# A change to a kernel

A Trainium2 kernel in raw Bass. Each change is traced through the code before it is run; then its result is given, and at the end why.

## The inputs

From the reference program:

~~~python
kernel_name = 'mk_flamingo_gated_d1_seqx_r8_6d6b5d'
~~~

The reference program's inputs, by name, type and shape:

~~~text
x: float32 [4, 256, 256]
ctx_1024: float32 [4, 256, 128]
g_xattn: float32 [1]
g_ffn: float32 [1]
L0_xattn_Wq: float32 [128, 128]
L0_xattn_bq: float32 [128]
L0_xattn_Wk: float32 [128, 128]
L0_xattn_bk: float32 [128]
L0_ffn_rw1: float32 [256, 128]
L0_ffn_rw2: float32 [128, 8]
L0_ffn_w1: float32 [8, 256, 1024]
L0_ffn_b1: float32 [8, 1024]
L0_ffn_w2: float32 [8, 1024, 256]
L0_ffn_b2: float32 [8, 256]
~~~

## The kernel

This version passes the check below. Parts that the changes do not touch are left out, as marked.

~~~python
import concourse.bass as bass
from concourse import mybir
from contextlib import ExitStack
P = 128
B, L, D = 4, 256, 256
C = 128
TOK = B * L
T = TOK // P
N_EXP, HID, TOPK = 8, 1024, 2
DC = D // P
HC = HID // P
RH = 128
EPS = 1e-5
BLOCKS = (TOPK * TOK + N_EXP + N_EXP * (P - 1)) // P
SLOTS = 1 << (BLOCKS * P - 1).bit_length()
ROWS_X = 1 + TOK + N_EXP
ZERO_TOKEN = 1 + TOK
SECOND = 2 * TOK
ROWS_Y = SECOND + TOK + 1
SKIP = 8 * TOK
QPE = 4
QUARTERS = QPE * N_EXP
QW = D * HID // P // 2
# ... lines 24 to 29 stand in the diff
C_LT = C_DESC + N_EXP
C_THR = C_LT + N_EXP * (N_EXP + 1)
C_BLK = C_THR + N_EXP
# ... lines 33 to 39 stand in the diff
    ACT = mybir.ActivationFunctionType
    X = mybir.AxisListType.X
    ctx = ExitStack()
    with ctx:
        def sb(name, shape, dt):
            return ctx.enter_context(nc.sbuf_tensor(name, shape, dt))
        def sem(name):
# ... lines 47 to 52 stand in the diff
        w1_hi, w1_lo = [w[:, :, :].rearrange("p (e q) n -> p e q n", q=QPE) for w in (w_hi, w_lo)]
        w2_hi, w2_lo = [w[:, :, :].rearrange("p (e j q) (c n) -> p e j (q c) n", j=2, q=2, n=D) for w in (w_hi, w_lo)]
        stage = sb("stage", [P, RING, QW], F32)
        w1_words = [w[:, :, :].bitcast(mybir.dt.int32).rearrange("p (e q) n -> p e (q n)", q=QPE) for w in (w_hi, w_lo)]
        FETCH_SLOT = QUARTERS % RING
# ... lines 58 to 64 stand in the diff
        cf = sb("cf", [P, T, C], F32)
        cfT = sb("cfT", [P, TOK], F32)
        qT = sb("qT", [P, TOK], F32)
        kT = sb("kT", [P, TOK], F32)
        prob = sb("prob", [P, 2, 2, L], F32)
# ... lines 70 to 75 left out
        lnx_flat = lnx[:, :, :].rearrange("p t n -> p (t n)")
# ... lines 77 to 83 left out
        prob_of = [prob[:, 0, :, :], prob[:, 1, :, :]] + [
            cf_flat[:, 2 * L * u:2 * L * u + 2 * L].rearrange("p (j n) -> p j n", j=2) for u in range(2)]
        b1r_s = sb("b1r_s", [HC * N_EXP, P], F32)
        b1r = b1r_s[:, :]
# ... lines 88 to 94 stand in the diff
        eps = sb("eps", [P, 1], F32)
        pull = sb("pull", [P, T], F32)
        bns = sb("bns", [P, T, 6], F32)
# ... lines 98 to 106 left out
        identb = sb("identb", [P, P], BF16)
        upper16 = sb("upper16", [P, P], F16)
        ones16 = sb("ones16", [P, P], F16)
        iota16 = sb("iota16", [P, P], F16)
# ... lines 111 to 136 left out
        gidx = sb("gidx", [P, BLOCKS], I32)
        yidx = sb("yidx", [P, BLOCKS], I32)
        yt2 = sb("yt2", [P, BLOCKS], F32)
        gcol = sb("gcol", [P, 4], I32)
        ycol = sb("ycol", [P, 2], I32)
        held = sb("held", [P, N_EXP + 4], F32)
        held_v = sb("held_v", [P, 1], F32)
        warm = sb("warm", [P, 3], F32)
        z = sb("z", [P, T], F32)
# ... lines 146 to 152 stand in the diff
        h_hi = cf[:, :, :].rearrange("p t n -> p (t n)").bitcast(F16).rearrange(
            "p (u c n) -> p u c n", u=2, c=HC)
# ... lines 155 to 160 stand in the diff
        scratch = bank[6]
        lg2, sc, dlg2 = [scratch[:, TE * n:TE * n + TE].rearrange("p (t e) -> p t e", t=T) for n in range(3)]
        at = 3 * TE
        pick = scratch[:, at:at + TOPK * T].rearrange("p (k t) -> p k t", k=TOPK)
        slot, r_i = [scratch[:, at + n * TOPK * T:at + (n + 1) * TOPK * T].bitcast(I32) for n in (1, 2)]
        r_f = scratch[:, at + 3 * TOPK * T:at + 4 * TOPK * T]
# ... lines 167 to 172 stand in the diff
        thr = cst[:, C_THR:C_THR + N_EXP]
        eend = cst[:, C_END:C_END + N_EXP]
# ... lines 175 to 180 stand in the diff
        in_router, in_bias = sem("in_router"), sem("in_bias")
        in_w = [sem(f"in_w{r}") for r in range(RING)]
        hi_ready, lo_pool, lo_dve = sem("hi_ready"), sem("lo_pool"), sem("lo_dve")
        v_step = sem("v_step")
        small_ready, zero_ready, zero_sent = sem("small_ready"), sem("zero_ready"), sem("zero_sent")
        filler_ready = sem("filler_ready")
        var_ready, std_ready = sem("var_ready"), sem("std_ready")
        tg_ready = sem("tg_ready")
        tr_w, tr_ctx = sem("tr_w"), sem("tr_ctx")
        wT_ready, ctxT_a, ctxT_v = sem("wT_ready"), sem("ctxT_a"), sem("ctxT_v")
        q_done, k_done, q_ready, k_ready = sem("q_done"), sem("k_done"), sem("q_ready"), sem("k_ready")
        rinv_ready = sem("rinv_ready")
        energy, max_ready, exp_ready, prob_ready = sem("energy"), sem("max_ready"), sem("exp_ready"), sem("prob_ready")
        tr_ln, tr_p, probT_ready = sem("tr_ln"), sem("tr_p"), sem("probT_ready")
        lnT_v, lnT_a = sem("lnT_v"), sem("lnT_a")
        mixed, x2_ready, xn_ready = sem("mixed"), sem("x2_ready"), sem("xn_ready")
        tr_xn, xnT_ready, xnT_v, rh_done, rh_ready, logits = sem("tr_xn"), sem("xnT_ready"), sem("xnT_v"), sem("rh_done"), sem("rh_ready"), sem("logits")
        high_ready, split_ready = sem("high_ready"), sem("split_ready")
        table_sent = [sem("table_sent0"), sem("table_sent1")]
        choice_ready, counted, onehot_ready, rest_ready, codes_done, index_ready, eb_ready = [
            sem(n) for n in ("choice_ready", "counted", "onehot_ready", "rest_ready", "codes_done", "index_ready",
                             "eb_ready")]
        yidx_ready = sem("yidx_ready")
        elg_ready, hh_ready, hi_pool = sem("elg_ready"), sem("hh_ready"), sem("hi_pool")
        w1_fetched = [sem("w1_fetched0"), sem("w1_fetched1")]
        gcol_ready, ycol_ready = sem("gcol_ready"), sem("ycol_ready")
        gathered = [sem(f"gathered{s}") for s in range(4)]
        used_ready = sem("used_ready")
# ... lines 209 to 216 stand in the diff
        def high_done(q):
            mine = [k for k in range(q + 1) if (k in POOL_HIGHS) == (q in POOL_HIGHS)]
            return (hi_pool if q in POOL_HIGHS else hi_ready), len(mine)
# ... lines 220 to 224 left out
        def wait_weights(engine, q):
            for dve in (False, True):
                mine = [k for k in range(q + 1) if by_dve(k) == dve]
                if mine:
                    engine.wait_ge(*low_done(mine[-1]))
        FIRST_DEV, SECOND_DEV = (1, 3), (2, 4, 5, 6)
        JN = BLOCKS // 2
        LEAST = (TOPK * TOK + N_EXP + P - 1) // P
        LEAST_LAST, LEAST_ODD = (LEAST - 1) // 2, LEAST // 2
        def count(engine, col, least, most):
            return engine.value_load(used_i[0:1, col:col + 1], min_val=0, max_val=most - least) + least
        def last_pair(engine):
            return count(engine, 0, LEAST_LAST, JN - 1)
        def odd_blocks(engine):
# ... lines 239 to 244 stand in the diff
            return isinstance(i, int) and i < NS
        def xg_slot(i, u):
            return i % 4 if static(i) else u
# ... lines 248 to 250 left out
        def scattered_by(i, u):
            if static(i):
                return scattered[Y_SLOT[i]], 16 * (i // 4 + 1)
            return scattered[u], 8 * (i - u) - 16
        def slot_free(engine, i, u):
            if not static(i):
                engine.wait_ge(scattered[u], 8 * (i - u) - 32)
            elif i >= 4:
                engine.wait_ge(scattered[Y_SLOT[i]], 16)
# ... lines 260 to 265 left out
        def _(sp):
            sp.dma_start(cst[:, :], consts).then_inc(in_cst, 16)
            sp.dma_start(cf[:, :, :], ctx_in.rearrange("b (p j) c -> p b j c", p=P)).then_inc(in_ctx, 16)
# ... lines 269 to 271 left out
            sp.dma_start(b1r, b1.rearrange("e (c p) -> (e c) p", p=P)).then_inc(in_bias, 16)
            sp.dma_start(rw1_s[:, :, :], rw1.rearrange("(d p) n -> p d n", p=P)).then_inc(in_router, 16)
            sp.dma_start(rw2_s[:, :], rw2).then_inc(in_router, 16)
            for q in range(QUARTERS):
                if q >= RING:
                    sp.wait_ge(*high_done(q - RING))
                    sp.wait_ge(*low_done(q - RING))
                if q == 16:
                    sp.wait_ge(gathered[0], 16)
                e, half = q // QPE, q % 2
                if q % QPE < 2:
                    src = w1[e, P * half:P * half + P, :]
                    dst = stage[:, q % RING, :]
                else:
                    src = w2[e, HID // 2 * half:HID // 2 * (half + 1), :].rearrange("(c p) n -> p c n", p=P)
# ... lines 287 to 293 stand in the diff
                    sp.wait_ge(h_done, 4 * j + 2 * u - 2)
                for h in range(2):
                    sp.dma_start(w1f[:, u, h, :].bitcast(I32).unsqueeze(1),
                                 w1_words[h][:, bass.ds(e, 1), 0:QW]).then_inc(w1_fetched[u], 16)
            sp.wait_ge(eb_ready, 1)
            wait_weights(sp, QUARTERS - 3)
            fetch_w1(JS, 0)
# ... lines 301 to 325 stand in the diff
        @block.gpsimd
        def _(pool):
            wait = pool.wait_ge
            def lows(a, b):
                for q in range(a, b):
                    if by_dve(q):
                        continue
                    wait(*high_done(q))
# ... lines 334 to 337 left out
            def own(a, b):
                for q in range(a, b):
                    wait(in_w[q % RING], 16 * (q // RING + 1))
                    nc.gpsimd.tensor_copy(w_hi[:, q, :], stage[:, q % RING, :]).then_inc(hi_pool, 1)
                    lows(q, q + 1)
            def token_low(b):
                wait(high_ready, b + 1)
                hi_p, lo_p = split[b][:, :, 0:D], split[b][:, :, D:2 * D].bitcast(BF16)
                nc.gpsimd.tensor_tensor(out=lo_p, in0=lnx[:, 2 * b:2 * b + 2, :], in1=hi_p,
                                        op=ALU.subtract).then_inc(split_ready, 1)
            def hold(n):
                nc.gpsimd.tensor_tensor(out=held[:, n:n + 1], in0=cst[:, 0:1], in1=cst[:, 0:1], op=ALU.add)
            def gather(i, u):
# ... lines 351 to 353 left out
                else:
                    nc.gpsimd.tensor_copy(gcol[:, s:s + 1], gidx[:, bass.ds(i, 1)]).then_inc(gcol_ready, 1)
                    wait(gcol_ready, i - NS + 1)
                    hold(NS + 2 + u)
                    rows = gcol[:, s:s + 1]
                nc.gpsimd.indirect_dma_start(
                    out=xg[:, s, :], out_offset=None, in_=x_table,
                    in_offset=bass.IndirectOffsetOnAxis(ap=rows, axis=0)).then_inc(gathered[s], 16)
            def refill(i, u, freed, landed):
                wait(tr_x, freed + 1)
                wait(gathered[xg_slot(i, u)], landed)
                gather(i, u)
            def put(i, u):
                slot_free(pool, i, u)
                if static(i):
                    rows = yidx[:, i:i + 1]
                else:
                    nc.gpsimd.tensor_copy(ycol[:, u:u + 1], yidx[:, bass.ds(i, 1)]).then_inc(ycol_ready, 1)
                    wait(ycol_ready, i - NS + 1)
                    rows = ycol[:, u:u + 1]
                wait(y_ready, i + 1)
                hold(i if static(i) else NS + u)
                nc.gpsimd.indirect_dma_start(
# ... lines 377 to 384 stand in the diff
            lows(8, 10)
            wait(index_ready, 1)
            wait(zero_sent, 32)
            for u in range(2):
                wait(table_sent[u], 32)
# ... lines 390 to 396 left out
            wait(yidx_ready, 1)
# ... lines 398 to 404 left out
            wait(index_ready, 2)
# ... lines 406 to 408 left out
            put(4, 0)
            put(5, 1)
            def pair(j):
                for u in range(2):
# ... lines 413 to 434 stand in the diff
                    nc.scalar.activation(w_hi[:, q, :], stage[:, q % RING, :], ACT.Copy).then_inc(hi_ready, 1)
            act.wait_ge(zero_ready, 1)
            act.dma_start(x_table[0:1, :], zrow[0:1, :]).then_inc(zero_sent, 16)
            act.dma_start(x_table[ZERO_TOKEN:ROWS_X, :], zrow).then_inc(zero_sent, 16)
            nc.scalar.activation(warm[:, 0:1], eps[:, :], ACT.Sqrt)
            act.wait_ge(tr_ctx, 2)
            nc.scalar.activation(cfT[:, 512:1024].rearrange("c (b p j) -> c b j p", b=2, j=2),
                                 bank[2][:, :].rearrange("c (b j p) -> c b j p", b=2, j=2), ACT.Copy).then_inc(ctxT_a, 1)
            def project(h):
                act.wait_ge(q_done, h + 1)
                nc.scalar.activation(qT[:, 512 * h:512 * h + 512], bank[3 + h][:, :], ACT.Identity,
                                     bias=bqk[:, 0:1]).then_inc(q_ready, 1)
                act.wait_ge(k_done, h + 1)
                nc.scalar.activation(kT[:, 512 * h:512 * h + 512], bank[5 + h][:, :], ACT.Identity,
                                     bias=bqk[:, 1:2]).then_inc(k_ready, 1)
# ... lines 450 to 455 left out
            def shares(b):
                act.wait_ge(rinv_ready, b + 1)
                for j in range(2):
                    last = nc.scalar.activation(diag[:, b, j, :], ident, ACT.Copy,
                                                scale=rinv[:, 2 * b + j:2 * b + j + 1])
# ... lines 461 to 547 left out
            def gelu_half(i, u, e, half):
# ... lines 549 to 554 left out
                last.then_inc(gelu_done, 1)
            def hidden_high(i, u, half):
                act.wait_ge(gelu_done, 2 * i + half + 1)
                if half == 0 and i > 1:
                    act.wait_ge(y_done, i - 1)
                nc.scalar.activation(h_hi[:, u, 4 * half:4 * half + 4, :],
                                     bank[(0 if u == 0 else 6) + half][:, :].rearrange("p (c n) -> p c n", n=P),
                                     ACT.Copy).then_inc(hh_ready, 1)
# ... lines 563 to 569 left out
            jl, used = last_pair(act), used_blocks(act)
            def gelus(i, u):
                e = act.value_load(eb[0:1, bass.ds(i, 1)], min_val=0, max_val=N_EXP - 1)
                for half in range(2):
                    gelu_half(i, u, e, half)
            with act.Fori(JS, JN - 1) as j:
                with act.If(j < jl):
# ... lines 577 to 584 stand in the diff
            def step(ins):
                steps[0] += 1
                ins.then_inc(v_step, 1)
                dve.wait_ge(v_step, steps[0])
            def low(q):
                dve.wait_ge(*high_done(q))
                nc.vector.tensor_tensor(out=w_lo[:, q, :], in0=stage[:, q % RING, :], in1=w_hi[:, q, :],
                                        op=ALU.subtract).then_inc(lo_dve, 1)
# ... lines 593 to 595 left out
            nc.vector.memset(cb[:, :], 1.0).then_inc(zero_ready, 1)
# ... lines 597 to 611 left out
            def maxima(b):
                dve.wait_ge(energy, b + 1)
                nc.vector.tensor_reduce(out=nmax[:, 2 * b:2 * b + 2],
                                        in_=bank[e_bank[b]][:, :].rearrange("p (j n) -> p j n", j=2),
                                        axis=X, op=ALU.max, negate=True).then_inc(max_ready, 1)
# ... lines 617 to 715 left out
            nc.vector.tensor_tensor(out=M16[:, T - 1:2 * T - 1, :], in0=E16[:, 0, :, :], in1=second,
                                    op=ALU.add).then_inc(choice_ready, 1)
# ... lines 718 to 727 left out
            with nc.allow_low_precision(reason="whole numbers below 2 ** 12, one of them above 0"):
                step(nc.vector.tensor_reduce(out=slot, in_=sprod.rearrange("p k t e -> p (k t) e"),
                                             axis=X, op=ALU.add))
            step(nc.vector.tensor_scalar(r_i, slot, P - 1, None, ALU.bitwise_and))
            step(nc.vector.tensor_copy(r_f, r_i))
# ... lines 733 to 739 stand in the diff
                                        in1=r_f[:, k:k + FOUR].unsqueeze(2).broadcast_to(kf),
                                        op=ALU.is_equal).then_inc(onehot_ready, 1)
            dve.wait_ge(codes_done, 1)
            first = bank[0][:, 0:N_EXP]
            step(nc.vector.tensor_copy(code[:, 0:N_EXP], first))
            nc.vector.scalar_tensor_tensor(out=gidx[:, 0:N_EXP], in0=code[:, 0:N_EXP], scalar=-1.0, in1=first,
                                           op0=ALU.mult, op1=ALU.max).then_inc(index_ready, 1)
# ... lines 747 to 757 left out
            def counts_of_choices():
                nc.vector.tensor_reduce(out=tot[:, :, :],
                                        in_=bank[5][:, 0:P].rearrange("p (k t e) -> p k e t", k=TOPK, t=T),
                                        axis=X, op=ALU.add).then_inc(yidx_ready, 1)
# ... lines 762 to 775 left out
            def rest_of_blocks(spare):
# ... lines 777 to 789 left out
                with nc.allow_low_precision(reason="whole numbers below 2 ** 12, one of them above 0"):
                    step(nc.vector.tensor_reduce(out=rslot, in_=rprod.rearrange("p k t e -> p (k t) e"),
                                                 axis=X, op=ALU.add))
# ... lines 793 to 809 left out
            def used_counts(spare):
# ... lines 811 to 813 left out
                used = ((0, P + LEAST_LAST * 2 * P, 2 * P), (1, LEAST_ODD * 2 * P, 2 * P), (2, LEAST * P, P))
# ... lines 815 to 844 left out
            def hidden_split(i, u, half):
                if half == 0:
                    dve.wait_ge(y_done, i - 1)
                dve.wait_ge(gelu_done, 2 * i + half + 1)
                nc.vector.tensor_copy(h_hi[:, u, 4 * half:4 * half + 4, :], hidden_of(u, half)).then_inc(hh_ready, 1)
                hidden_low(i, u, half)
            def y_copy(i, u):
                dve.wait_ge(y_done, i + 1)
                slot_free(dve, i, u)
                nc.vector.tensor_copy(ysb[:, y_slot(i, u), :], bank[4 + u][:, 0:D]).then_inc(y_ready, 1)
            wp2 = wprod.rearrange("p k t e -> p k (t e)")
            def weights_of_choices():
                dve.wait_ge(elg_ready, 1)
                step(nc.vector.tensor_reduce(out=z[:, :], in_=elg[:, :, :], axis=X, op=ALU.add))
                step(nc.vector.reciprocal(z[:, :], z[:, :]))
                step(nc.vector.tensor_tensor(out=wp2, in0=e2,
                                             in1=elg[:, :, :].rearrange("p t e -> p (t e)").unsqueeze(1).broadcast_to(kte),
                                             op=ALU.mult))
                step(nc.vector.tensor_reduce(out=wk[:, :, :], in_=wprod, axis=X, op=ALU.add))
                step(nc.vector.scalar_tensor_tensor(out=wk[:, :, :], in0=wk[:, :, :], scalar=tg[:, 1:2],
                                                    in1=z[:, :].unsqueeze(1).broadcast_to([P, TOPK, T]),
                                                    op0=ALU.mult, op1=ALU.mult))
            def constant_weights(k):
                if k == 0:
                    step(nc.vector.tensor_scalar(act_f[:, :, :], tot[:, :, :], 0.0, None, ALU.is_gt))
                step(nc.vector.tensor_tensor(out=dcat[:, k, :, :], in0=e_bc(act_f[:, k, :]), in1=E16[:, k, :, :],
                                             op=ALU.subtract))
                step(nc.vector.tensor_tensor(out=dcat[:, k, :, :], in0=dcat[:, k, :, :], in1=t_bc(wk[:, k, :]),
                                             op=ALU.mult))
                step(nc.vector.tensor_tensor(out=wprod[:, k, :, :], in0=e_bc(act_f[:, k, :]), in1=t_bc(wk[:, k, :]),
                                             op=ALU.mult))
            def constant_sum():
                nc.vector.tensor_tensor(out=cat[:, :, 0:N_EXP], in0=dcat[:, 0, :, :], in1=dcat[:, 1, :, :], op=ALU.add)
                nc.vector.scalar_tensor_tensor(out=cat[:, :, 2 * N_EXP:CAT], in0=mv[:, :, 0:1], scalar=-1.0,
# ... lines 879 to 884 stand in the diff
            nc.vector.tensor_copy(b1T[:, :], bank[7][:, 0:HC * N_EXP])
            low(10)
            low(11)
# ... lines 888 to 893 left out
            behind = {0: (17,), 2: (21,), 3: (24,), 5: (28, 29), 6: (31,)}
            for i in range(NS - 1):
# ... lines 896 to 906 left out
                elif i == 4:
                    experts_of_blocks(aside[u])
                    used_counts(aside[u])
                for q in behind.get(i, ()):
# ... lines 911 to 917 stand in the diff
                else:
                    hidden_split(i - 1, 1, 1)
# ... lines 920 to 968 stand in the diff
            e_bank = [1, 2, 0, 7]
            def keep_busy(n, b, data):
                for _ in range(n):
                    mm(bank[b][:, :], data[:, 0:P], data, start=True, stop=True)
# ... lines 973 to 984 left out
            def project(h):
# ... lines 986 to 990 left out
                mm(bank[3 + h][:, :], wqkT[:, 0, :], cfT[:, 512 * h:512 * h + 512], start=True, stop=True).then_inc(q_done, 1)
# ... lines 992 to 1164 left out
            for i in range(NS):
                u = i % 2
                wait_weights(pe, QPE * i + 1)
                for c in range(HC):
# ... lines 1169 to 1171 left out
                    if i:
# ... lines 1173 to 1179 left out
                        elif i == NS - 1 and c == 3:
                            pe.wait_ge(used_ready, 1)
                            jl = last_pair(pe)
                        elif i == NS - 1 and c == 5:
                            used = used_blocks(pe)
# ... lines 1185 to 1198 left out
            def pair(j):
                i = 2 * j
                eb_ = first_half(j)
                load_experts(j + 1)
                for c in range(HC):
                    up(i + 1, 1, None, c)
                    if c == 3:
                        tokens_tr(i + 2, 0)
                    down(i, 0, eb_, c)
            wait_weights(pe, QUARTERS - 1)
            with pe.Fori(JS, JN - 1) as j:
# ... lines 1210 to 1245 stand in the diff
    import numpy as np
    c = np.zeros((P, C_ALL), np.float32)
    p = np.arange(P)
# ... lines 1249 to 1258 left out
    c[:, C_BLK:C_BLK + BLOCKS] = P * np.arange(BLOCKS)
    t = np.arange(T)
    token = 1 + L * (t // 2)[None, :] + 2 * p[:, None] + (t % 2)[None, :]
# ... lines 1262 to 1267 stand in the diff
    import concourse.bacc as _bacc
    from concourse import mybir as _mybir
# ... lines 1270 to 1283 left out
~~~

## The check

Each version is built for the chip and then run in the instruction-level simulator with its race detector on. The run must end, and the outputs must be finite and agree with the reference within bounds. A version can fail by a data race, a semaphore race, a deadlock, NaN or inf, wrong values, a read of memory that it has not written, or a refusal by the build. The simulator fills memory that was never written with NaN and refuses most reads of bytes that still belong to an earlier tile. The race detector takes semaphore waits and drains, with what follows from them, as order. Queue order serves between TensorE's matmuls and transposes, except in the row-tile case below; on another engine it does not order a compute instruction's write after an earlier compute instruction's read, whatever the distance. It also counts as data races, when nothing orders them, two engines on one PSUM bank and 32-partition quadrant, reads included; two matmuls from different row tiles of one tiling mode into one bank and quadrant; and two Pool instructions in which different Q7 cores both read or both write the same 16 partitions, the cores being counted from each operand's start partition. A wait on an engine's compute instruction covers its earlier compute instructions. Most reads of SBUF or PSUM bytes last written under another tensor's name are refused, padding included.

## Change 1, to the kernel above

~~~diff
--- before.py
+++ after.py
@@ -24,6 +24,8 @@
 RING = 6
 PIECE = 256
 CAT = 2 * N_EXP + 1
+PARTS_A, PARTS_B = (0, 0, 0, 1, 1, 2), (0, 1, 2, 0, 1, 0)
+KCAT = len(PARTS_A) * CAT
 BIG = 1e30
 C_ID, C_UP, C_IOTA = 0, P, 2 * P
 C_DESC = 3 * P
@@ -33,7 +35,9 @@
 C_TOK = C_BLK + BLOCKS
 C_DUM = C_TOK + TOPK * T
 C_END = C_DUM + N_EXP
-C_ALL = C_END + N_EXP
+C_TILE = C_END + N_EXP
+C_PART = C_TILE + T
+C_ALL = C_PART + 3
 def flamingo_moe_kernel(nc, x, ctx_in, g_x, g_f, Wq, bq, Wk, bk, rw1, rw2, w1, b1, w2, b2, consts, out):
     F32, F16, BF16, I32 = mybir.dt.float32, mybir.dt.float16, mybir.dt.bfloat16, mybir.dt.int32
     ALU = mybir.AluOpType
@@ -47,6 +51,7 @@
             return ctx.enter_context(nc.semaphore(name))
         x_table = nc.dram_tensor("x_table", [ROWS_X, 2 * D], F16, kind="Internal").ap()
         y_table = nc.dram_tensor("y_table", [ROWS_Y, D], F32, kind="Internal").ap()
+        w_table = nc.dram_tensor("w_table", [ROWS_Y, 1], F32, kind="Internal").ap()
         w_hi = sb("w_hi", [P, QUARTERS, QW], F16)
         w_lo = sb("w_lo", [P, QUARTERS, QW], BF16)
         filler = w_hi[:, QUARTERS - 1, 0:512]
@@ -58,7 +63,8 @@
         w1f = stage[:, FETCH_SLOT:FETCH_SLOT + 4, :].rearrange("p (u h) n -> p u h n", u=2)
         w1f_hi = [w1f[:, u, 0, :].bitcast(F16).rearrange("p (d n) -> p d n", d=DC) for u in range(2)]
         w1f_lo = [w1f[:, u, 1, :].bitcast(BF16).rearrange("p (d n) -> p d n", d=DC) for u in range(2)]
-        y_in = stage[:, :, :].rearrange("p a (b n) -> p (a b) n", n=D)
+        y_in = stage[:, 0:2, :].rearrange("p a (b n) -> p (a b) n", n=D)
+        y_in2 = w_hi[:, 0:QPE, :].rearrange("p a n -> p (a n)").bitcast(F32).rearrange("p (t n) -> p t n", n=D)
         cst = sb("cst", [P, C_ALL], F32)
         xs = sb("xs", [P, T, D], F32)
         lnx = sb("lnx", [P, T, D], F32)
@@ -88,7 +94,7 @@
         rw1_s = sb("rw1_s", [P, DC, RH], F32)
         rw2_s = sb("rw2_s", [P, N_EXP], F32)
         b1T = sb("b1T", [P, HC * N_EXP], F32)
-        cb = sb("cb", [CAT, D], F32)
+        cb = sb("cb", [KCAT, D], F32)
         bqk = sb("bqk", [P, 2], F32)
         gate = sb("gate", [P, 2], F32)
         tg = sb("tg", [P, 2], F32)
@@ -146,7 +152,16 @@
         wk = sb("wk", [P, TOPK, T], F32)
         act_f = sb("act_f", [P, TOPK, N_EXP], F32)
         cat = sb("cat", [P, T, CAT], F32)
-        catT = kT[0:CAT, :]
+        catT = kT[:, 0:4 * P].bitcast(BF16)[0:KCAT, :]
+        cb_rest, cat_rest = qT[0:KCAT, 0:D], qT[:, 0:T * CAT].rearrange("p (t e) -> p t e", t=T)
+        cb_parts = [qT[0:KCAT, D + P * n:D + P * n + P].bitcast(BF16) for n in range(3)]
+        cb_split = qT[0:KCAT, D + 3 * P:D + 4 * P].bitcast(BF16)
+        cat_split = lnx_flat[:, 4 * D:4 * D + T * KCAT // 2].bitcast(BF16).rearrange("p (t e) -> p t e", t=T)
+        zeros = lnx_flat[:, 7 * D:8 * D]
+        owner = prob[:, :, :, :].rearrange("p a b n -> p (a b n)").bitcast(F16).rearrange("p (u t n) -> p u t n", u=2, t=T)
+        last_token = sb("last_token", [P, 2], F32)
+        last_row = sb("last_row", [P, 2], I32)
+        w_slot = sb("w_slot", [P, 2], F32)
         xg = probT[:, :, :, :].rearrange("p a b n -> p (a b n)").bitcast(F16).rearrange(
             "p (u n) -> p u n", u=4)
         xT = cfT[:, 0:2 * D].bitcast(F16).rearrange("p (u n) -> p u n", u=2)
@@ -155,6 +170,8 @@
         h_lo = lnT[:, :, :, :].rearrange("p a b n -> p (a b n)").bitcast(BF16).rearrange(
             "p (u c n) -> p u c n", u=2, c=HC)
         ysb = lnx_flat[:, 0:4 * D].rearrange("p (u n) -> p u n", u=4)
+        yw_hi = [ysb[:, 2 + u, 0:P].bitcast(F16) for u in range(2)]
+        yw_lo = [ysb[:, 2 + u, P:D].bitcast(BF16) for u in range(2)]
         bank = [ctx.enter_context(nc.psum_tensor(f"bank{i}", [P, 512], F32)) for i in range(8)]
         tokens_p = bank[1][:, L:L + T]
         dlg = bank[3][:, 0:TE].rearrange("p (t e) -> p t e", t=T)
@@ -167,6 +184,7 @@
         second = scratch[:, 4 * TE:5 * TE].rearrange("p (t e) -> p t e", t=T)
         sprod = scratch[:, 6 * TE:8 * TE].rearrange("p (k t e) -> p k t e", k=TOPK, t=T)
         aside = [bank[2 + u][:, 2 * P:4 * P] for u in range(2)]
+        tile_of = [aside[1 - u][:, 0:T] for u in range(2)]
         ident = cst[:, C_ID:C_ID + P]
         desc = cst[:, C_DESC:C_DESC + N_EXP]
         lt = cst[:, C_LT:C_LT + N_EXP * (N_EXP + 1)].rearrange("p (a b) -> p a b", a=N_EXP)
@@ -175,6 +193,8 @@
         iota_b = cst[:, C_BLK:C_BLK + BLOCKS]
         tokp1 = cst[:, C_TOK:C_TOK + TOPK * T].rearrange("p (k t) -> p k t", k=TOPK)
         dcode = cst[:, C_DUM:C_DUM + N_EXP]
+        tile_base = cst[:, C_TILE:C_TILE + T]
+        in_part = [cst[0:KCAT, C_PART + n:C_PART + n + 1] for n in range(3)]
         in_cst, in_ctx, in_wqk, in_bqk, in_gate = [
             sem(n) for n in ("in_cst", "in_ctx", "in_wqk", "in_bqk", "in_gate")]
         in_x = [sem("in_x0"), sem("in_x1")]
@@ -209,8 +229,13 @@
         scattered = [sem(f"scattered{s}") for s in range(4)]
         tr_x, xT_ready, h_done, gelu_done, h_ready, y_done, y_ready = [
             sem(n) for n in ("tr_x", "xT_ready", "h_done", "gelu_done", "h_ready", "y_done", "y_ready")]
-        tr_cat, catT_ready, cat_ready, in_cb, const_done, out_ready, out_sent = [
-            sem(n) for n in ("tr_cat", "catT_ready", "cat_ready", "in_cb", "const_done", "out_ready", "out_sent")]
+        tr_cat, catT_ready, cat_ready, cat_split_ready, cb_ready, in_cb, out_ready, out_sent = [
+            sem(n) for n in ("tr_cat", "catT_ready", "cat_ready", "cat_split_ready", "cb_ready", "in_cb", "out_ready",
+                             "out_sent")]
+        weights_sent, row_ready, zeros_ready, zeros_sent, in_w_slot, owner_ready = [
+            sem(n) for n in ("weights_sent", "row_ready", "zeros_ready", "zeros_sent", "in_w_slot", "owner_ready")]
+        high_y, low_y = [[sem(f"{n}_y{u}") for u in range(2)] for n in ("high", "low")]
+        first_scaled, first_added, all_added = sem("first_scaled"), sem("first_added"), sem("all_added")
         in_y = [[sem(f"in_y{k}_{q}") for q in range(T // 2)] for k in range(TOPK)]
         DVE_QUARTERS = (6, 7, 10, 11, 12, 13, 15, 17, 18, 19, 21, 22, 24, 25, 26, 28, 29, 30, 31)
         POOL_HIGHS = (0, 1, 2, 3, 4, 5)
@@ -239,6 +264,8 @@
             return count(engine, 1, LEAST_ODD, JN)
         def used_blocks(engine):
             return count(engine, 2, LEAST, BLOCKS)
+        OUT_BANK = (2, 3, 6, 7)
+        FOUR = 4
         NS = N_EXP
         JS = NS // 2
         def static(i):
@@ -287,7 +314,8 @@
                     dst = stage[:, q % RING, :].rearrange("p (c n) -> p c n", n=D)
                 sp.dma_start(dst, src).then_inc(in_w[q % RING], 16)
             sp.wait_ge(zero_ready, 2)
-            sp.dma_start(cb[N_EXP:2 * N_EXP, :], b2).then_inc(in_cb, 16)
+            for g in range(len(PARTS_B)):
+                sp.dma_start(cb[CAT * g + N_EXP:CAT * g + 2 * N_EXP, :], b2).then_inc(in_cb, 16)
             def fetch_w1(j, u):
                 e = sp.value_load(eb[0:1, bass.ds(2 * j + u, 1)], min_val=0, max_val=N_EXP - 1)
                 if not isinstance(j, int) or j > JS:
@@ -301,25 +329,30 @@
             fetch_w1(JS, 1)
             sp.wait_ge(used_ready, 1)
             jl, odd = last_pair(sp), odd_blocks(sp)
-            with sp.Fori(JS + 1, JN - 1) as j:
+            for j in (JS + 1, JS + 2):
+                for u in range(2):
+                    fetch_w1(j, u)
+            for i in range(JS, NS):
+                sp.wait_ge(*scattered_by(i, i % 2))
+            for g in range(len(PARTS_B)):
+                sp.dma_start(cb[CAT * g:CAT * g + N_EXP, :],
+                             y_table[ZERO_TOKEN:ZERO_TOKEN + N_EXP, :]).then_inc(in_cb, 16)
+            with sp.Fori(JS + 3, JN - 1) as j:
                 with sp.If(j < jl):
                     for u in range(2):
                         fetch_w1(j, u)
             for u in range(2):
                 fetch_w1(jl, u)
-            for i in range(JS, NS):
-                sp.wait_ge(*scattered_by(i, i % 2))
-            sp.dma_start(cb[0:N_EXP, :], y_table[ZERO_TOKEN:ZERO_TOKEN + N_EXP, :]).then_inc(in_cb, 16)
-            sp.wait_ge(scattered[0], 16 * jl - 16)
-            sp.wait_ge(scattered[1], 16 * odd - 32)
+            wait_weights(sp, QUARTERS - 1)
+            sp.wait_ge(zeros_sent, 32)
+            sp.wait_ge(scattered[0], 16 * jl - 32)
+            sp.wait_ge(scattered[1], 16 * odd - 48)
+            for k, q in ((0, 0), (0, 1), (1, 0), (0, 2), (1, 1), (0, 3), (1, 2), (1, 3)):
+                r0 = 1 + k * SECOND + 2 * q * P
+                sp.dma_start((y_in, y_in2)[k][:, 2 * q:2 * q + 2, :],
+                             y_table[r0:r0 + 2 * P, :].rearrange("(p t) n -> p t n", p=P)).then_inc(in_y[k][q], 16)
             for q in range(T // 2):
-                for k in range(TOPK):
-                    r0 = 1 + k * SECOND + 2 * q * P
-                    sp.dma_start(y_in[:, k * T + 2 * q:k * T + 2 * q + 2, :],
-                                 y_table[r0:r0 + 2 * P, :].rearrange("(p t) n -> p t n", p=P)
-                                 ).then_inc(in_y[k][q], 16)
-            for q in range(T // 2):
-                sp.wait_ge(out_ready, 2 * q + 2)
+                sp.wait_ge(out_ready, q + 1)
                 sp.dma_start(out.rearrange("b (p j) n -> p b j n", p=P)[:, q, :, :],
                              y_in[:, 2 * q:2 * q + 2, :]).then_inc(out_sent, 16)
             sp.wait_ge(out_sent, 16 * (T // 2))
@@ -377,8 +410,8 @@
                     out=y_table, out_offset=bass.IndirectOffsetOnAxis(ap=rows, axis=0),
                     in_=ysb[:, y_slot(i, u), :], in_offset=None, bounds_check=ROWS_Y - 1,
                     oob_is_err=False).then_inc(scattered[y_slot(i, u)], 16)
-            nc.gpsimd.dma_start(gate[:, 0:1], g_x.rearrange("(o a) -> o a", a=1).broadcast_to([P, 1])).then_inc(in_gate, 16)
-            nc.gpsimd.dma_start(gate[:, 1:2], g_f.rearrange("(o a) -> o a", a=1).broadcast_to([P, 1])).then_inc(in_gate, 16)
+            nc.gpsimd.dma_start(bqk[:, 0:1], bq.rearrange("(p a) -> p a", a=1)).then_inc(in_bqk, 16)
+            nc.gpsimd.dma_start(bqk[:, 1:2], bk.rearrange("(p a) -> p a", a=1)).then_inc(in_bqk, 16)
             own(0, 6)
             for b in range(4):
                 token_low(b)
@@ -413,22 +446,51 @@
                     refill(2 * j + 2 + u, u, 2 * j + u, 16 * (j - 1))
                     put(2 * j - 2 + u, u)
             pool.wait_ge(used_ready, 1)
-            jl, used = last_pair(pool), used_blocks(pool)
+            jl, odd, used = last_pair(pool), odd_blocks(pool), used_blocks(pool)
             pair(JS)
-            with pool.Fori(JS + 1, JN - 1) as j:
+            nc.gpsimd.memset(zeros, 0.0).then_inc(zeros_ready, 1)
+            nc.gpsimd.memset(w_slot[:, :], 0.0).then_inc(zeros_ready, 1)
+            for u, b in ((0, 2 * jl), (1, 2 * odd - 1)):
+                nc.gpsimd.tensor_copy(last_row[:, u:u + 1], yidx[:, bass.ds(b, 1)]).then_inc(row_ready, 1)
+            pair(JS + 1)
+            wait(zeros_ready, 2)
+            nc.gpsimd.dma_start(w_table[0:1, :], zeros[0:1, 0:1]).then_inc(weights_sent, 16)
+            nc.gpsimd.dma_start(w_table[1 + TOK:1 + SECOND, :].rearrange("(p j) o -> p (j o)", p=P),
+                                zeros[:, 0:TOK // P]).then_inc(weights_sent, 16)
+            wait(cat_ready, 1)
+            for k in range(TOPK):
+                nc.gpsimd.dma_start(w_table[1 + k * SECOND:1 + k * SECOND + TOK, :].rearrange(
+                    "(b p j) o -> p b (j o)", b=B, j=2), wk[:, k, :].rearrange("p (b j) -> p b j", b=B)).then_inc(
+                        weights_sent, 16)
+            pair(JS + 2)
+            wait(weights_sent, 64)
+            wait(row_ready, 2)
+            for u in range(2):
+                nc.gpsimd.indirect_dma_start(
+                    out=w_slot[:, u:u + 1], out_offset=None, in_=w_table,
+                    in_offset=bass.IndirectOffsetOnAxis(ap=last_row[:, u:u + 1], axis=0), bounds_check=ROWS_Y - 1,
+                    oob_is_err=False).then_inc(in_w_slot, 16)
+            pair(JS + 3)
+            for u in range(2):
+                nc.gpsimd.indirect_dma_start(
+                    out=y_table, out_offset=bass.IndirectOffsetOnAxis(ap=last_row[:, u:u + 1], axis=0),
+                    in_=zeros, in_offset=None, bounds_check=ROWS_Y - 1, oob_is_err=False).then_inc(zeros_sent, 16)
+            with pool.Fori(JS + 4, JN - 1) as j:
                 with pool.If(j < jl):
                     pair(j)
-            for u in range(2):
-                put(2 * jl - 2 + u, u)
-            put(2 * jl, 0)
+            put(2 * jl - 2, 0)
             with pool.If(2 * jl + 1 < used):
-                put(2 * jl + 1, 1)
+                put(2 * jl - 1, 1)
+            for q in range(T // 2):
+                wait(first_scaled, q + 1)
+                nc.gpsimd.tensor_tensor(out=y_in[:, 2 * q:2 * q + 2, :], in0=y_in[:, 2 * q:2 * q + 2, :],
+                                        in1=xs[:, 2 * q:2 * q + 2, :], op=ALU.add).then_inc(first_added, 1)
         @block.scalar
         def _(act):
             act.dma_start(wqk[:, 0, :], Wq).then_inc(in_wqk, 16)
             act.dma_start(wqk[:, 1, :], Wk).then_inc(in_wqk, 16)
-            act.dma_start(bqk[:, 0:1], bq.rearrange("(p a) -> p a", a=1)).then_inc(in_bqk, 16)
-            act.dma_start(bqk[:, 1:2], bk.rearrange("(p a) -> p a", a=1)).then_inc(in_bqk, 16)
+            act.dma_start(gate[:, 0:1], g_x.rearrange("(o a) -> o a", a=1).broadcast_to([P, 1])).then_inc(in_gate, 16)
+            act.dma_start(gate[:, 1:2], g_f.rearrange("(o a) -> o a", a=1).broadcast_to([P, 1])).then_inc(in_gate, 16)
             def high(a, b):
                 for q in range(a, b):
                     act.wait_ge(in_w[q % RING], 16 * (q // RING + 1))
@@ -577,8 +639,36 @@
                     for u in range(2):
                         gelus(2 * j + u, u)
             gelus(2 * jl, 0)
+            def catT_copies():
+                act.wait_ge(tr_cat, 1)
+                for h in range(2):
+                    nc.scalar.activation(catT[:, 4 * P * h:4 * P * (h + 1)], aside[h].bitcast(BF16)[0:KCAT, :],
+                                         ACT.Copy).then_inc(catT_ready, 1)
+            def high_of_y(i, u):
+                act.wait_ge(y_done, i + 1)
+                act.wait_ge(in_w_slot, 32)
+                act.wait_ge(scattered[2 + u], 32)
+                nc.scalar.activation(yw_hi[u], bank[4 + u][:, 0:D], ACT.Copy, scale=w_slot[:, u:u + 1]).then_inc(high_y[u], 1)
+            def scale_first(q):
+                act.wait_ge(in_y[0][q], 16)
+                for t in (2 * q, 2 * q + 1):
+                    last = nc.scalar.activation(y_in[:, t, :], y_in[:, t, :], ACT.Copy, scale=wk[:, 0, t:t + 1])
+                last.then_inc(first_scaled, 1)
             with act.If(2 * jl + 1 < used):
                 gelus(2 * jl + 1, 1)
+                catT_copies()
+                high_of_y(2 * jl, 0)
+                scale_first(0)
+                high_of_y(2 * jl + 1, 1)
+                scale_first(1)
+            with act.Else():
+                catT_copies()
+                high_of_y(2 * jl - 1, 1)
+                scale_first(0)
+                scale_first(1)
+                high_of_y(2 * jl, 0)
+            for q in range(2, T // 2):
+                scale_first(q)
         @block.vector
         def _(dve):
             steps = [0]
@@ -733,7 +823,6 @@
             nc.vector.scalar_tensor_tensor(out=oh_first.rearrange("p k t e -> p k (t e)"), in0=rank2, scalar=float(P),
                                            in1=Etok[:, :, :, :].rearrange("p k t e -> p k (t e)"),
                                            op0=ALU.is_lt, op1=ALU.mult)
-            FOUR = 4
             kf = [P, FOUR, P]
             for k in range(0, TOPK * T, FOUR):
                 nc.vector.tensor_tensor(out=ohr[:, k:k + FOUR, :], in0=iota16[:, :].unsqueeze(1).broadcast_to(kf),
@@ -879,6 +968,35 @@
                                                in1=pull[:, :].unsqueeze(2), op0=ALU.mult, op1=ALU.mult)
                 nc.vector.tensor_tensor(out=cat[:, :, N_EXP:2 * N_EXP], in0=wprod[:, 0, :, :], in1=wprod[:, 1, :, :],
                                         op=ALU.add).then_inc(cat_ready, 1)
+            def cat_parts():
+                dve.wait_ge(cat_ready, 1)
+                part = [cat_split[:, :, CAT * g:CAT * (g + 1)] for g in range(len(PARTS_A))]
+                step(nc.vector.tensor_copy(part[0], cat[:, :, :]))
+                step(nc.vector.tensor_tensor(out=cat_rest, in0=cat[:, :, :], in1=part[0], op=ALU.subtract))
+                step(nc.vector.tensor_copy(part[3], cat_rest))
+                nc.vector.tensor_tensor(out=part[5], in0=cat_rest, in1=part[3], op=ALU.subtract).then_inc(cat_split_ready, 1)
+                nc.vector.tensor_copy(part[1], part[0]).then_inc(cat_split_ready, 1)
+                nc.vector.tensor_copy(part[2], part[0]).then_inc(cat_split_ready, 1)
+                nc.vector.tensor_copy(part[4], part[3]).then_inc(cat_split_ready, 1)
+            def constant_parts():
+                dve.wait_ge(in_cb, 16 * 2 * len(PARTS_B))
+                step(nc.vector.tensor_copy(cb_parts[0], cb[:, :]))
+                step(nc.vector.tensor_tensor(out=cb_rest, in0=cb[:, :], in1=cb_parts[0], op=ALU.subtract))
+                step(nc.vector.tensor_copy(cb_parts[1], cb_rest))
+                step(nc.vector.tensor_tensor(out=cb_parts[2], in0=cb_rest, in1=cb_parts[1], op=ALU.subtract))
+            def constant_choice():
+                step(nc.vector.tensor_scalar(cb_split, cb_parts[0], in_part[0], None, ALU.mult))
+                step(nc.vector.scalar_tensor_tensor(out=cb_split, in0=cb_parts[1], scalar=in_part[1], in1=cb_split,
+                                                    op0=ALU.mult, op1=ALU.add))
+                nc.vector.scalar_tensor_tensor(out=cb_split, in0=cb_parts[2], scalar=in_part[2], in1=cb_split,
+                                               op0=ALU.mult, op1=ALU.add).then_inc(cb_ready, 1)
+            def owners(u, b):
+                step(nc.vector.tensor_copy(last_token[:, u:u + 1], gidx[:, bass.ds(b, 1)]))
+                step(nc.vector.tensor_scalar(tile_of[u], tile_base, last_token[:, u:u + 1], 0.5, ALU.add, ALU.mult))
+                for t in range(0, T, FOUR):
+                    nc.vector.tensor_tensor(out=owner[:, u, t:t + FOUR, :], in0=iota16[:, :].unsqueeze(1).broadcast_to(kf),
+                                            in1=tile_of[u][:, t:t + FOUR].unsqueeze(2).broadcast_to(kf),
+                                            op=ALU.is_equal).then_inc(owner_ready, 1)
             scatter_rows(0, N_EXP, first, scratch[:, 0:N_EXP])
             counts_of_choices()
             dve.wait_ge(tr_w, 2)
@@ -911,7 +1029,7 @@
                     low(q)
                 hidden_low(i + 1, 1 - u, 0)
                 y_copy(i, u)
-            def pair(j):
+            def pair(j, between=(), behind=()):
                 i = 2 * j
                 if isinstance(j, int) and j == JS:
                     hidden_low(i - 1, 1, 1)
@@ -920,49 +1038,58 @@
                 xT_copy(i + 1, 1)
                 hidden_split(i, 0, 0)
                 y_copy(i - 1, 1)
+                for work in between:
+                    work()
                 hidden_split(i, 0, 1)
                 xT_copy(i + 2, 0)
                 hidden_split(i + 1, 1, 0)
                 y_copy(i, 0)
-            pair(JS)
-            weights_of_choices()
-            constant_weights(0)
-            pair(JS + 1)
-            constant_weights(1)
-            constant_sum()
+                for work in behind:
+                    work()
+            pair(JS, behind=(weights_of_choices,))
             dve.wait_ge(used_ready, 1)
-            jl, used = last_pair(dve), used_blocks(dve)
-            with dve.Fori(JS + 2, JN - 1) as j:
+            jl, odd, used = last_pair(dve), odd_blocks(dve), used_blocks(dve)
+            pair(JS + 1, (lambda: constant_weights(0), lambda: constant_weights(1)), (constant_sum, cat_parts))
+            pair(JS + 2, (lambda: owners(0, 2 * jl),), (lambda: owners(1, 2 * odd - 1),))
+            pair(JS + 3, (constant_parts,), (constant_choice,))
+            with dve.Fori(JS + 4, JN - 1) as j:
                 with dve.If(j < jl):
                     pair(j)
+            def low_of_y(u):
+                dve.wait_ge(high_y[u], 1)
+                nc.vector.scalar_tensor_tensor(out=yw_lo[u], in0=bank[4 + u][:, 0:D], scalar=w_slot[:, u:u + 1], in1=yw_hi[u],
+                                               op0=ALU.mult, op1=ALU.subtract).then_inc(low_y[u], 1)
+            def add_second(q):
+                dve.wait_ge(first_added, q + 1)
+                dve.wait_ge(in_y[1][q], 16)
+                for t in (2 * q, 2 * q + 1):
+                    last = nc.vector.scalar_tensor_tensor(out=y_in[:, t, :], in0=y_in2[:, t, :], scalar=wk[:, 1, t:t + 1],
+                                                          in1=y_in[:, t, :], op0=ALU.mult, op1=ALU.add)
+                step(last)
             hidden_split(2 * jl - 1, 1, 1)
             xT_copy(2 * jl + 1, 1)
             hidden_split(2 * jl, 0, 0)
-            y_copy(2 * jl - 1, 1)
-            hidden_split(2 * jl, 0, 1)
             with dve.If(2 * jl + 1 < used):
+                y_copy(2 * jl - 1, 1)
+                hidden_split(2 * jl, 0, 1)
                 hidden_split(2 * jl + 1, 1, 0)
-            y_copy(2 * jl, 0)
-            with dve.If(2 * jl + 1 < used):
+                low_of_y(0)
                 hidden_split(2 * jl + 1, 1, 1)
-                y_copy(2 * jl + 1, 1)
-            dve.wait_ge(tr_cat, 1)
-            for half in range(2):
-                nc.vector.tensor_copy(catT[:, 512 * half:512 * half + 512],
-                                      bank[half][0:CAT, :]).then_inc(catT_ready, 1)
+                add_second(0)
+                low_of_y(1)
+                add_second(1)
+            with dve.Else():
+                hidden_split(2 * jl, 0, 1)
+                low_of_y(1)
+                add_second(0)
+                add_second(1)
+                low_of_y(0)
+            for q in range(2, T // 2):
+                add_second(q)
             for q in range(T // 2):
-                dve.wait_ge(in_y[0][q], 16)
-                dve.wait_ge(const_done, q + 1)
-                for t in (2 * q, 2 * q + 1):
-                    last = nc.vector.scalar_tensor_tensor(
-                        out=y_in[:, t, :], in0=y_in[:, t, :], scalar=wk[:, 0, t:t + 1],
-                        in1=bank[(2, 3, 6, 7)[q]][:, (t % 2) * D:(t % 2 + 1) * D], op0=ALU.mult, op1=ALU.add)
-                step(last)
-                dve.wait_ge(in_y[1][q], 16)
-                for t in (2 * q, 2 * q + 1):
-                    nc.vector.scalar_tensor_tensor(
-                        out=y_in[:, t, :], in0=y_in[:, T + t, :], scalar=wk[:, 1, t:t + 1],
-                        in1=y_in[:, t, :], op0=ALU.mult, op1=ALU.add).then_inc(out_ready, 1)
+                dve.wait_ge(all_added, q + 1)
+                nc.vector.tensor_tensor(out=y_in[:, 2 * q:2 * q + 2, :], in0=bank[OUT_BANK[q]][:, :].rearrange(
+                    "p (t n) -> p t n", t=2), in1=y_in[:, 2 * q:2 * q + 2, :], op=ALU.add).then_inc(out_ready, 1)
         @block.tensor
         def _(pe):
             mm, tr = nc.tensor.matmul, nc.tensor.transpose
@@ -1210,36 +1337,51 @@
                 with pe.If(j < jl):
                     pair(j)
             eb_ = first_half(jl)
-            def residual_to(q):
-                mm(bank[(2, 3, 6, 7)[q]][:, :], ident, xs[:, 2 * q:2 * q + 2, :].rearrange("p t n -> p (t n)"),
-                   start=True, stop=False)
+            pe.wait_ge(cat_split_ready, 4)
+            pe.wait_ge(xT_ready, 2 * jl + 2)
+            for t in range(T):
+                last = tr(aside[t // 4].bitcast(BF16)[0:KCAT, P * (t % 4):P * (t % 4) + P], cat_split[:, t, :], identb[:, :])
+            last.then_inc(tr_cat, 1)
+            def constants_of(q):
+                for t in (2 * q, 2 * q + 1):
+                    mm(bank[OUT_BANK[q]][:, (t % 2) * D:(t % 2 + 1) * D], catT[:, P * t:P * t + P], cb_split,
+                       start=(t % 2 == 0), stop=False)
+            def owned_by(u, final):
+                pe.wait_ge(high_y[u], 1)
+                pe.wait_ge(low_y[u], 1)
+                for t in range(T):
+                    o = bank[OUT_BANK[t // 2]][:, (t % 2) * D:(t % 2 + 1) * D]
+                    mm(o, owner[:, u, t, :], yw_hi[u], start=False, stop=False)
+                    last = mm(o, owner[:, u, t, :], yw_lo[u], start=False, stop=final)
+                    if final and t % 2:
+                        last.then_inc(all_added, 1)
+            def first_constants():
+                pe.wait_ge(cb_ready, 1)
+                pe.wait_ge(catT_ready, 2)
+                constants_of(0)
+                constants_of(1)
             with pe.If(2 * jl + 1 < used):
                 for c in range(HC):
                     up(2 * jl + 1, 1, None, c)
                     down(2 * jl, 0, eb_, c)
                 el = pe.value_load(eb[0:1, bass.ds(2 * jl + 1, 1)], min_val=0, max_val=N_EXP - 1)
-                residual_to(0)
+                first_constants()
                 for c in range(HC):
                     down(2 * jl + 1, 1, el, c)
+                constants_of(2)
+                constants_of(3)
+                pe.wait_ge(owner_ready, 2 * T // FOUR)
+                owned_by(0, False)
+                owned_by(1, True)
             with pe.Else():
-                residual_to(0)
+                first_constants()
                 for c in range(HC):
                     down(2 * jl, 0, eb_, c)
-            pe.wait_ge(gelu_done, 2 * used)
-            pe.wait_ge(xT_ready, 2 * jl + 2)
-            pe.wait_ge(cat_ready, 1)
-            for t in range(T):
-                last = tr(bank[t // 4][0:CAT, P * (t % 4):P * (t % 4) + P], cat[:, t, :], ident)
-            last.then_inc(tr_cat, 1)
-            for q in range(1, T // 2):
-                residual_to(q)
-            pe.wait_ge(catT_ready, 2)
-            pe.wait_ge(in_cb, 32)
-            for t in range(T):
-                last = mm(bank[(2, 3, 6, 7)[t // 2]][:, (t % 2) * D:(t % 2 + 1) * D], catT[:, P * t:P * t + P],
-                          cb[:, :], start=False, stop=(t % 2 == 1))
-                if t % 2:
-                    last.then_inc(const_done, 1)
+                constants_of(2)
+                constants_of(3)
+                pe.wait_ge(owner_ready, 2 * T // FOUR)
+                owned_by(1, False)
+                owned_by(0, True)
 _INS = ['x', 'ctx_1024', 'g_xattn', 'g_ffn', 'L0_xattn_Wq', 'L0_xattn_bq', 'L0_xattn_Wk', 'L0_xattn_bk',
         'L0_ffn_rw1', 'L0_ffn_rw2', 'L0_ffn_w1', 'L0_ffn_b1', 'L0_ffn_w2', 'L0_ffn_b2']
 def shape_constants():
@@ -1262,6 +1404,9 @@
     c[:, C_TOK:C_TOK + TOPK * T] = np.concatenate([token, -token], axis=1)
     c[e, C_DUM + e] = ZERO_TOKEN + e
     c[:, C_END:C_END + N_EXP] = P
+    c[:, C_TILE:C_TILE + T] = -(1 + L * (t // 2) + t % 2)[None, :]
+    for g, part in enumerate(PARTS_B):
+        c[CAT * g:CAT * (g + 1), C_PART + part] = 1
     return c
 def kernel(**inputs):
     import numpy as _np
~~~

### Trace

1. Hunks in order.
   - Constants: `PARTS_A`, `PARTS_B`, `KCAT` = 6·17 = 102, columns `C_TILE` and `C_PART`.
   - New DRAM table `w_table`; `y_in` shrinks to `stage[:, 0:2]`, and `y_in2` lies on `w_hi[:, 0:4]`.
   - `cb` grows to 102 rows. `catT` becomes a bf16 view of `kT`; the cb and cat parts lie on `qT`, `cat_split` and `zeros` on `lnx`, `owner` on `prob`. `last_token`, `last_row` and `w_slot` are new.
   - `yw_hi` and `yw_lo` use ysb slots 2 and 3; `tile_of` uses banks 3 and 2.
   - Semaphores: `const_done` goes; `cat_split_ready`, `cb_ready`, `weights_sent`, `zeros_sent`, `in_w_slot`, `owner_ready`, `high_y`, `low_y`, `first_scaled`, `first_added`, `all_added` and others come.
   - SP: six copies of b2 and of the constant rows, static fetches for j = 5 and 6, new thresholds, reordered `in_y`.
   - Pool: swaps the bqk and gate loads, builds `w_table`, gathers weights, scatters zeros, adds `xs`.
   - ACT: copies catT, makes the high part of y, scales the first choice, in If and Else.
   - DVE: splits, owners, `low_of_y`, `add_second` in If and Else, final add.
   - PE: transposes into `aside`, constants, one-hot matmuls. Host constants are filled.

2. Sizes. BLOCKS = 3072/128 = 24, JN = 12, LEAST = 2183//128 = 17, LEAST_LAST = 8. So jl is at least 8, and static pairs 4 to 7 always exist. `cat_split` takes 8·102/2 = 408 words from 1024 to 1432, below `zeros` at 1792. `owner` needs 2·8·128 = 2048 f16, which is exactly `prob`. `y_in2` takes 4·1024 f16 = 2048 words... the slice holds 4·1024 elements per partition only if QW is 1024 f16 values; that deserves a recount.

3. Recount for step 2. QW = 256·1024/128/2 = 1024, so `w_hi[:, 0:4]` is 4096 f16 = 2048 fp32 = 8·256. The view fits. `y_in` is 2·1024 fp32 = 8·256 and also fits.

4. Do the scatter thresholds match with the last two blocks unscattered? Slot 0 gets two static scatters plus even blocks 8 to 2jl−2: 32 + 16(jl−4) = 16jl−32, as written. Slot 1 gets odd blocks 9 to 2·odd−3: 32 + 16(odd−5) = 16·odd−48, as written. `put(2 * jl - 1, 1)` is issued only when block 2jl+1 exists, where odd = jl+1; the counts agree. `in_cb` reaches 12·16 = 192, the value awaited.

5. Is `w_table` fully written before the gather? Row 0, rows 1+TOK to 1+2·TOK, and the two choices cover ROWS_Y. Four DMAs make 64, and `wait(weights_sent, 64)` closes it. `w_slot` is zeroed first, with `wait(zeros_ready, 2)` in between, so skipped rows stay 0.

6. Does `tile_of` collide with PE transposes in banks 2 and 3? `owners(0)` writes bank 3 after `xT_copy(i + 1, 1)` and before `hidden_split(i, 0, 1)`, whose result the later `down` pieces consume; the transpose of block i+3 comes after those. `owners(1)` writes bank 2 after `xT_copy(i + 2, 0)`, before the next pair's splits. The wait lines of `down` are left out; on the printed order this looks sound. The values are right: (token − base)/2 = p for the owning tile, and half-integers or values outside 0 to 127 elsewhere.

7. PSUM groups. `constants_of` uses start=True on even t, clearing the bank's bits; odd t then overwrites its clear columns, as the Trainium skill's PSUM page states for `first_mm`. With final=False the `owned_by` matmuls accumulate. `all_added` has four increments in the code, one per bank.

8. ysb slots 2 and 3: `act.wait_ge(scattered[2 + u], 32)` covers both static scatters of each. The DVE low part follows `high_y[u]`, so the two engines never read bank 4+u together.

9. Now the DVE tail and its counter. The helper is
   `steps[0] += 1`, `ins.then_inc(v_step, 1)`, `dve.wait_ge(v_step, steps[0])`.
   `steps` is a Python list, advanced while the code is built; `v_step` is advanced only by instructions that run. `add_second` ends in `step(last)`. Before this change no printed step stood inside a runtime branch: the old tail called `step(last)` in the plain `for q` loop, after the Ifs.

10. Run it by hand with N = `steps[0]` at entry to the branch.
    - If branch at build: `add_second(0)` waits for N+1, `add_second(1)` for N+2.
    - Else branch at build, continuing the same list: `add_second(0)` waits for N+3, `add_second(1)` for N+4.
    - After both: `add_second(2)` waits for N+5, `add_second(3)` for N+6.

11. Runtime, even number of blocks (If taken). v_step goes N+1, N+2, and both waits pass. `add_second(2)` raises it to N+3 and then waits for N+5. Nothing else increments `v_step` but DVE instructions behind that wait, so DVE stops for ever.

12. Runtime, odd number of blocks (Else taken). `add_second(0)` raises v_step to N+1 and waits for N+3. DVE stops there, before `low_of_y(0)`; PE then stops in `owned_by(0, True)` on `low_y[0]`.

13. Could something restore the count? The branch bodies are printed whole: neither saves nor resets `steps[0]`, and the If body has no padding increments. `pair` in the dynamic Fori adds none either, since its `between` and `behind` are empty there. In the taken-If case `out_ready` is never raised, as its instructions sit after `add_second(3)`; SP then waits on `out_ready` without end.

14. Remaining places, briefly. The `y_in2` write overlies expert 0's weights while the last two blocks may still read weights. The addresses are dynamic, and only an assignment of a last block to expert 0 would meet it; with blocks past the eighth presumably in expert order, that is unlikely (`experts_of_blocks` is left out). `cat_rest` and `cb_rest` share `qT`, with later `step` waits between the read and the rewrite.

15. Weighing. The possible race in step 14 depends on the routing; the step count fails on either branch and every schedule. The forecast is a hang in the tail of the Vector engine, with a `v_step` threshold two above what can be reached.

Verdict before the run: it deadlocks (chance of passing: 3 in 100).

### Result

The version deadlocked.

~~~text
DeadlockException: Deadlock detected!
simulate(): machine quiescent with 37 timeline(s) still parked — deadlock:
  core 0 I-2407: parked on SemWait { wait: SyncWait { sync_type: semaphore, id: 118, ant_name: Some("v_step"), wait_mode: sem_ge_imm, wait_value: Some(86), wait_reg: None }, receive_overhead_ns: 11 }
  core 0 I-4367: parked on SemWait { wait: SyncWait { sync_type: semaphore, id: 205, ant_name: Some("low_y0"), wait_mode: sem_ge_imm, wait_value: Some(1), wait_reg: None }, receive_overhead_ns: 29 }
~~~

## Why change 1 failed

Another version passed the same check. Against the failing version (the hunks that bear on the fault; 3 others are left out):

~~~diff
--- before.py
+++ after.py
@@ -235,7 +236,8 @@
         weights_sent, row_ready, zeros_ready, zeros_sent, in_w_slot, owner_ready = [
             sem(n) for n in ("weights_sent", "row_ready", "zeros_ready", "zeros_sent", "in_w_slot", "owner_ready")]
         high_y, low_y = [[sem(f"{n}_y{u}") for u in range(2)] for n in ("high", "low")]
-        first_scaled, first_added, all_added = sem("first_scaled"), sem("first_added"), sem("all_added")
+        first_scaled, first_added, both_added, all_added = [
+            sem(n) for n in ("first_scaled", "first_added", "both_added", "all_added")]
         in_y = [[sem(f"in_y{k}_{q}") for q in range(T // 2)] for k in range(TOPK)]
         DVE_QUARTERS = (6, 7, 10, 11, 12, 13, 15, 17, 18, 19, 21, 22, 24, 25, 26, 28, 29, 30, 31)
         POOL_HIGHS = (0, 1, 2, 3, 4, 5)
@@ -1065,7 +1068,7 @@
                 for t in (2 * q, 2 * q + 1):
                     last = nc.vector.scalar_tensor_tensor(out=y_in[:, t, :], in0=y_in2[:, t, :], scalar=wk[:, 1, t:t + 1],
                                                           in1=y_in[:, t, :], op0=ALU.mult, op1=ALU.add)
-                step(last)
+                last.then_inc(both_added, 1)
             hidden_split(2 * jl - 1, 1, 1)
             xT_copy(2 * jl + 1, 1)
             hidden_split(2 * jl, 0, 0)
@@ -1087,6 +1090,7 @@
             for q in range(2, T // 2):
                 add_second(q)
             for q in range(T // 2):
+                dve.wait_ge(both_added, q + 1)
                 dve.wait_ge(all_added, q + 1)
                 nc.vector.tensor_tensor(out=y_in[:, 2 * q:2 * q + 2, :], in0=bank[OUT_BANK[q]][:, :].rearrange(
                     "p (t n) -> p t n", t=2), in1=y_in[:, 2 * q:2 * q + 2, :], op=ALU.add).then_inc(out_ready, 1)
~~~

The cause is `step(last)` inside `add_second`, which is called within `with dve.If(2 * jl + 1 < used):` and again within `with dve.Else():`. `steps[0]` is a Python count that grows in both bodies while the program is built. `v_step` grows only in the body that runs.

With N the count on entry, the If body waits for N+1 and N+2, the Else body for N+3 and N+4, and the loop after them for N+5 and N+6. The parked `low_y0` points to the Else path. On the If path `low_of_y(0)` precedes every `add_second`. On the Else path it follows two of them, and PE sits in `owned_by(0, True)`. There `add_second(0)` raises `v_step` to N+1 and waits for N+3, likely the printed 86, so N would be 83. On the If path DVE could not pass `add_second(2)` (not run).

The repair declares `both_added`, replaces the step with `last.then_inc(both_added, 1)`, and adds `dve.wait_ge(both_added, q + 1)` before the final add. Either path raises it four times, so this cures the count and keeps the order.

The deciding rule comes from the code: the threshold counts both branches, the semaphore one. A chip would hang too, since the Trainium skill's "Debugging Trainium Hangs" lists unsatisfiable semaphore waits as a cause.

The trace in hindsight. The forecast was right, and by the true cause. Steps 9 to 12 decided it. Step 12 names the path that the message shows: DVE two short at N+3, PE on `low_y[0]`. The recounts agree: thresholds `16 * jl - 32` and `16 * odd - 48`, 64 for `weights_sent`, 192 for `in_cb`.

Step 8 took "both static scatters of each" without the left-out `Y_SLOT`. Step 6 rested on left-out waits of `down`, and step 14 on the left-out `experts_of_blocks`. The race that step 14 left open, `y_in2` over expert 0's weights, is not touched by the printed hunks of the passing version. Three hunks are left out, so whether it still stands there is not shown; if it does, the check did not meet it with these inputs. The pass settles nothing for another routing or for a chip.

To carry over. When a helper that counts semaphore steps in Python is moved into a runtime If and Else, compare the count built over both bodies with the increments of one body, and check every later wait on that semaphore.
